# A change to a kernel

A Trainium2 kernel in raw Bass. Each change is traced through the code before it is run; then its result is given, and at the end why.

## The inputs

From the reference program:

~~~python
kernel_name = 'mk_hybrid_d1_jaxref_r8_95f911'
~~~

The reference program's inputs, by name, type and shape:

~~~text
L0_attn_a_x: float32 [2, 1024, 128]
L0_attn_a_W_kv_down: float32 [128, 128]
L0_attn_a_W_k_up: float32 [128, 128]
L0_attn_a_W_v_up: float32 [128, 128]
L0_attn_a_W_q: float32 [128, 128]
L0_attn_a_W_q_rope: float32 [128, 32]
L0_attn_a_W_k_rope: float32 [128, 32]
L0_attn_a_W_o: float32 [128, 128]
L0_attn_b_qkv_weights: float32 [128, 384]
L0_ffn_router_w: float32 [8, 128]
L0_ffn_w1: float32 [8, 128, 512]
L0_ffn_b1: float32 [8, 512]
L0_ffn_w2: float32 [8, 512, 128]
L0_ffn_b2: float32 [8, 128]
~~~

## The kernel

This version passes the check below. Parts that the changes do not touch are left out, as marked.

~~~python
from contextlib import ExitStack
import concourse.bass as bass
import numpy as np
from concourse import mybir
ALU = mybir.AluOpType
ACT = mybir.ActivationFunctionType
AX = mybir.AxisListType
F32 = mybir.dt.float32
BF16 = mybir.dt.bfloat16
I32 = mybir.dt.int32
F32R = mybir.dt.float32r
P = 128
B, T, D = 2, 1024, 128
NT = B * T // P
NH, HD, DR = 16, 8, 32
CH = 512
NCH = B * T // CH
# ... lines 18 to 20 left out
CAPACITY = max(1, int(T * 2.0 / NE) + 1)
EPS = 1e-5
GUESS = float(0x5F3759DF)
GH = 4
NG = NH // GH
GROUPS = B * NG
VW = 32
QSLOT, KSLOT = (0, 0, 1), (0, 1, 0)
NBUF = 3
WAYS, STRIP = 4, 64
KB, MB = len(QSLOT) * HD, STRIP - 1
R2 = len(QSLOT) * DR
M0 = R2 + len(QSLOT) * HD
NEG = -1.0e30
QT = T // P
# ... lines 36 to 71 left out
TURN = [(j, len(PIECES[c])) for j, (n, c) in enumerate(HALVES)]
# ... lines 73 to 87 left out
    at = order.index(TURN[0]) + 1 + EARLY
# ... lines 89 to 134 left out
    at = [u for u, _, what, q in EVENTS if what == "gate"]
# ... lines 136 to 159 left out
def rope_new(n):
    return n < NBUF or n // NG != (n - NBUF) // NG
def rope_load(n):
    return rope_new(n) and n % NG == 0
# ... lines 164 to 175 left out
def constants(nc, ctx, m, a):
    sem = lambda name: ctx.enter_context(nc.semaphore(name))
    made, loaded = sem("c_made"), sem("c_loaded")
    turned = sem("c_turned")
    with ExitStack() as local:
# ... lines 181 to 186 left out
        with nc.Block() as block:
# ... lines 188 to 209 left out
            def _(act):
# ... lines 211 to 214 left out
                for i, src in enumerate((a["W_q_rope"], a["W_k_rope"])):
                    act.dma_start(m.w_rope[:, i, 0, :], src).then_inc(m.weights_in, 16)
                    act.dma_start(m.w_rope[:, i, 1, :].rearrange("p (s r) -> p s r", s=2)[:, 0, :],
                                  src[:, DR // 2:DR]).then_inc(m.weights_in, 16)
                    act.dma_start(m.w_rope[:, i, 1, :].rearrange("p (s r) -> p s r", s=2)[:, 1, :],
                                  src[:, 0:DR // 2]).then_inc(m.weights_in, 16)
# ... lines 221 to 261 left out
def chunk_norm_vector(dve, m, s, c):
    for t in chunk_tiles(c):
        dve.tensor_scalar(m.xn[:, t, :], m.x[:, t, :], m.mv[:, t, 0:1], m.sc[:, 2, t:t + 1],
                          ALU.subtract, ALU.mult).then_inc(s.xn_by_vector, 1)
def chunk_join(dve, m, s, c):
    rows = slice(c * TPC, (c + 1) * TPC)
    s.link(dve, dve.tensor_tensor(m.x[:, rows, :], m.x[:, rows, :], m.attn[:, rows, :], ALU.add))
class NormSemaphores:
    def __init__(self, sem, by_vector):
        self.chain, self.scaled = sem("norm"), sem("scaled")
        self.xn_by_act, self.xn_by_vector = sem("xn_by_act"), sem("xn_by_vector")
        self.by_vector = by_vector
        self.by_act = [c for c in range(NCH) if c not in by_vector]
        self.count = 0
    def mark(self, instruction):
        instruction.then_inc(self.chain, 1)
        self.count += 1
        return self.count
    def link(self, dve, instruction):
        dve.wait_ge(self.chain, self.mark(instruction))
    def wait_xn(self, pe, t):
        c, i = divmod(t, TPC)
        if c in self.by_vector:
            pe.wait_ge(self.xn_by_vector, self.by_vector.index(c) * TPC + i + 1)
        else:
            pe.wait_ge(self.xn_by_act, self.by_act.index(c) * TPC + i + 1)
class Memory:
    pass
IDLE = {"project": {"a": 0, "b": 36}, "attend": {"a": 34, "b": 10}, "piece": 2, "sum": 8, "turn": [(24, 0, 8, 0), (4, 4, 22, 0)],
        "logits": [(4, 4, 3, 3), (4, 4, 3, 3)]}
def keep_busy(pe, m, to, count):
    for _ in range(count):
        pe.matmul(to.rearrange("p (a w) -> p a w", a=2), m.ident_b[:, :], m.mask_s[:, :, :], start=True, stop=True,
                  skip_group_check=True)
def load_group(eng, m, kind, n, loaded, sides="kq"):
    if kind == "b":
        for side, t in ((side, {"k": m.k2, "q": m.q2}[side][n % WAYS]) for side in sides):
            for h in range(GH):
                at = h % 2 * STRIP
                eng.dma_start(t[at:at + KB, h // 2, :].bitcast(F32),
                              m.scratch[side][n, :, :, h * T:(h + 1) * T].rearrange("s d t -> (s d) t")
                              ).then_inc(loaded[n % WAYS], 16)
        return
    for side, t in ((side, {"k": m.k2, "q": m.q2}[side][n % NBUF]) for side in sides):
        if n and rope_load(n):
            eng.dma_start(t[0:R2, 0, :].bitcast(F32),
                          m.scratch["r"][n // NG, "qk".index(side), :, :, :].rearrange("s d t -> (s d) t")
                          ).then_inc(loaded[n % NBUF], 16)
        eng.dma_start(t[R2:M0, :, :].bitcast(F32), m.scratch[side][n, :, :, :].rearrange("s d (h t) -> (s d) h t", h=GH)
                      ).then_inc(loaded[n % NBUF], 16)
class Stage:
    pass
def project_stage(nc, ctx, m, a, kind, sb, loaded):
    k = f"p{kind}"
    sem = lambda name: ctx.enter_context(nc.semaphore(f"{k}_{name}"))
    s = NormSemaphores(sem, [0])
    turned, xt_ready = sem("turned"), sem("xt_ready")
    mm, copied, split = sem("mm"), sem("copied"), sem("split")
    chain, first, ones_set = sem("chain"), sem("first"), sem("ones_set")
    stored_q, stored_k = ([sem(f"stored_{side}{b}") for b in range(B)] for side in "qk")
    latent = kind == "a"
    if latent:
        rope_in, tab_in = [sem(f"rope_in_{side}") for side in "qk"], sem("tab_in")
        fuse_mm, fused = sem("fuse_mm"), sem("fused")
    per = 3 if latent else 2
    xn_ps, one_ps, q_ps, k_ps, v_ps = m.banks[:, 0:2, :], m.banks[:, 2, :], m.banks[:, 3, :], m.banks[:, 4, :], m.banks[:, 5, :]
    q_hl, k_hl = m.q_hl, m.k_hl
    wq = sb("wq", [P, D], F32)
    if latent:
        wk, wv, wr, w_kv_t = (sb(f"w{n}", [P, D], F32) for n in ("k", "v", "r", "kv_t"))
        r_ps = [m.banks[:, 6 + i, :] for i in range(2)]
        rot_all, tab_all = sb("rot", [P, 2, CH], F32), sb("tab", [P, 2, T], F32R)
        turns, rot, tab = rot_all[:, 0, :], rot_all[0:2 * DR, 1, :], tab_all[:, 0, :].bitcast(F32)
# ... lines 335 to 341 stand in the diff
    by_row = lambda w: w.rearrange("p (g h d) -> p g d h", g=NG, h=GH)
    def k_dst(c, part):
        if latent:
            return k_hl[:, part, c * CH:(c + 1) * CH]
        b, s0, n = c * CH // T, (c * CH % T) // HD, CH // HD
        return k_hl[:, part, b * T:(b + 1) * T].rearrange("p (b s) -> p b s", b=HD)[:, :, s0:s0 + n]
    def k_src():
        return k_ps if latent else k_ps.rearrange("p (s b) -> p b s", b=HD)
    def vector(dve):
        link = chainer(dve, chain)
        link(dve.tensor_copy(as_rows(wq[:, :]), by_row(m.w_q[:, :] if latent else m.w_qkv[:, 0:D])))
        chunk_measure(dve, m, s, 0)
        chunk_measure(dve, m, s, 1)
        chunk_scale(dve, m, s, 0, 2)
        dve.wait_ge(s.scaled, 2)
        chunk_norm_vector(dve, m, s, 0)
        chunk_measure(dve, m, s, 2)
        chunk_measure(dve, m, s, 3)
        chunk_scale(dve, m, s, 2, 2)
        for c in range(NCH):
            tok = slice(c * CH, (c + 1) * CH)
            dve.wait_ge(first, 2 * c + 1)
            dve.tensor_tensor(q_hl[:, 1, tok], q_ps, q_hl[:, 0, tok].bitcast(F32), ALU.subtract
                              ).then_inc(split, 1)
            dve.wait_ge(first, 2 * c + 2)
            dve.tensor_tensor(k_dst(c, 1), k_src(), k_dst(c, 0).bitcast(F32), ALU.subtract).then_inc(split, 1)
            if latent:
                dve.wait_ge(mm, n_mm * c + 3)
                if c == 0:
                    dve.wait_ge(tab_in, 16)
                pos = slice(c * CH % T, c * CH % T + CH)
                link(dve.tensor_tensor(turns, r_ps[c % 2], tab[:, pos], ALU.mult))
                link(dve.tensor_tensor(rot, turns[0:2 * DR, :], turns[2 * DR:, :], ALU.add))
# ... lines 375 to 384 stand in the diff
            act.wait_ge(fuse_mm, 1)
            act.activation(w_kv_t[:, :], one_ps[:, 0:P], ACT.Copy).then_inc(fused, 1)
            for sw in range(2):
                act.activation(wr[:, 2 * sw * DR:(2 * sw + 1) * DR], m.w_rope[:, 0, sw, :], ACT.Copy).then_inc(fused, 1)
            act.wait_ge(fuse_mm, 2)
            act.activation(as_rows(wk[:, :]), by_row(one_ps[:, P:2 * P]), ACT.Copy).then_inc(fused, 1)
            act.activation(wv[:, :], one_ps[:, 2 * P:3 * P], ACT.Copy).then_inc(fused, 1)
            for sw in range(2):
                act.activation(wr[:, (2 * sw + 1) * DR:(2 * sw + 2) * DR], one_ps[:, 3 * P + sw * DR:3 * P + (sw + 1) * DR],
                               ACT.Copy).then_inc(fused, 1)
        def take(c):
            act.wait_ge(turned, c + 1)
            act.activation(m.xt[:, c * CH:(c + 1) * CH], xn_ps[:, c % 2, :], ACT.Copy).then_inc(xt_ready, 1)
        take(0)
        chunk_norm(act, m, s, 1, 2)
        for c in range(NCH):
            tok = slice(c * CH, (c + 1) * CH)
            base = n_mm * c
            act.wait_ge(mm, base + 1)
            act.activation(q_hl[:, 0, tok], q_ps, ACT.Copy).then_inc(first, 1)
            if c + 2 < NCH:
                chunk_norm(act, m, s, c + 2, 4)
            act.wait_ge(mm, base + 2)
# ... lines 408 to 416 stand in the diff
    def tensor(pe):
        def turn(c):
            for i in range(TPC):
                s.wait_xn(pe, c * TPC + i)
                if c >= 2 and i == 0:
                    pe.wait_ge(xt_ready, c - 1)
                last = pe.transpose(xn_ps[:, c % 2, i * P:(i + 1) * P], m.xn[:, c * TPC + i, :], m.ident[:, :])
            last.then_inc(turned, 1)
        if latent:
            pe.transpose(one_ps[:, 0:P], m.w_kv[:, :], m.ident[:, :]).then_inc(fuse_mm, 1)
            pe.wait_ge(fused, 1)
            for at, w in ((1, m.w_k), (2, m.w_v)):
                pe.matmul(one_ps[:, at * P:(at + 1) * P], w_kv_t[:, :], w[:, :], start=True, stop=True)
            pe.matmul(one_ps[:, 3 * P:3 * P + 2 * DR], w_kv_t[:, :], m.w_rope[:, 1, :, :].rearrange("p s r -> p (s r)"),
                      start=True, stop=True).then_inc(fuse_mm, 1)
        keep_busy(pe, m, one_ps[:, 0:2 * P], IDLE["project"][kind])
        turn(0)
        for c in range(NCH):
            tok = slice(c * CH, (c + 1) * CH)
            pe.wait_ge(xt_ready, c + 1)
            xt = m.xt[:, tok]
            if c:
                pe.wait_ge(split, per * (c - 1) + 1)
            if c == 0:
                pe.wait_ge(chain, 1)
                if latent:
                    pe.wait_ge(fused, 7)
            pe.matmul(q_ps, wq[:, :], xt,
                      start=True, stop=True).then_inc(mm, 1)
            if c + 1 < NCH:
                turn(c + 1)
            if c:
                pe.wait_ge(split, per * (c - 1) + 2)
            pe.matmul(k_ps, wk[:, :] if latent else m.w_qkv[:, D:2 * D], xt, start=True, stop=True).then_inc(mm, 1)
            if latent:
                if c >= 2:
                    pe.wait_ge(split, per * (c - 1))
                pe.matmul(r_ps[c % 2], wr[:, :], xt, start=True, stop=True).then_inc(mm, 1)
            if c:
                pe.wait_ge(copied, c)
            for i in range(TPC):
                last = pe.matmul(v_ps[:, i * P:(i + 1) * P], m.xt[:, c * CH + i * P:c * CH + (i + 1) * P],
                                 wv[:, :] if latent else m.w_qkv[:, 2 * D:3 * D], start=True, stop=True)
            last.then_inc(mm, 1)
    def gpsimd(pool):
        if latent:
            link = chainer(pool, ones_set)
            for par in range(2):
# ... lines 465 to 470 stand in the diff
            for q, k in zip(m.q2, m.k2):
                link(pool.memset(q[:, :, :].bitcast(F32), 0.0))
                link(pool.memset(k[:, :, :].bitcast(F32), 1.0))
    def store_q(sp, b, groups, done):
        for g in groups:
            for s, part in enumerate(QSLOT):
                sp.dma_start(m.scratch["q"][b * NG + g, s, :, :].rearrange("d (h t) -> (d h) t", h=GH),
                             q_hl[g * GH * HD:(g + 1) * GH * HD, part, b * T:(b + 1) * T].bitcast(F32)
                             ).then_inc(done, 16)
    def store_k(sp, b, groups, done):
        for g in groups:
            rows = k_hl[g * GH * HD:(g + 1) * GH * HD, :, b * T:(b + 1) * T].bitcast(F32)
            for s, part in enumerate(KSLOT):
                to = m.scratch["k"][b * NG + g, s, :, :]
                if latent:
                    sp.dma_start(to.rearrange("d (h t) -> (d h) t", h=GH), rows[:, part, :]).then_inc(done, 16)
                else:
                    sp.dma_start(to.rearrange("b (p s) -> p b s", p=GH * HD),
                                 rows[:, part, :].rearrange("p (b s) -> p b s", b=HD)).then_inc(done, 16)
    def store_r(sp, b, done):
        if latent:
            for s in range(len(QSLOT)):
                for i, part in enumerate((QSLOT[s], KSLOT[s])):
                    sp.dma_start(m.scratch["r"][b, i, s, :, :],
                                 r_hl[DR * i:DR * (i + 1), part, b * T:(b + 1) * T].bitcast(F32)).then_inc(done, 16)
    def sync(sp):
        if latent:
            for i, t in enumerate(m.k2):
# ... lines 499 to 513 stand in the diff
        store_q(sp, 0, range(1, NG), stored_q[0])
        if latent:
            sp.wait_ge(split, per * NCH)
            store_r(sp, 1, stored_r)
            store_q(sp, 1, range(NG // 2), stored_q[1])
    def first_keys(act):
        store_k(act, 0, range(1, NG), stored_k[0])
        if latent:
            store_q(act, 1, range(NG // 2, NG), stored_q[1])
    def second_group(sp):
        sp.wait_ge(stored_q[0], 16 * stores_q[0])
        sp.wait_ge(stored_k[0], 16 * stores_k[0])
        if not latent:
            sp.wait_ge(ones_set, 2 * WAYS)
        load_group(sp, m, kind, 1, loaded)
    def second_batch(sp):
        if not latent:
            sp.wait_ge(split, per * NCH)
            store_q(sp, 1, range(NG), stored_q[1])
        store_k(sp, 1, range(NG), stored_k[1])
    stage = Stage()
    stage.vector, stage.scalar, stage.tensor, stage.gpsimd, stage.sync = vector, scalar, tensor, gpsimd, sync
    stage.stored_q, stage.stores_q, stage.stored_k, stage.stores_k = stored_q, stores_q, stored_k, stores_k
    if latent:
        stage.free, stage.rope_in, stage.stored_r = (rot_all, tab_all), rope_in, stored_r
    stage.copied, stage.split, stage.splits = copied, split, per * NCH
    stage.first_keys, stage.second_group, stage.second_batch = first_keys, second_group, second_batch
    return stage
def attention_stage(nc, ctx, m, a, kind, sb, loaded, before, norm):
    k = f"t{kind}"
    latent = kind == "a"
    sem = lambda name: ctx.enter_context(nc.semaphore(f"{k}_{name}"))
    scale = float(1.0 / np.sqrt(HD + DR)) if latent else float(1.0 / np.sqrt(HD))
    NH2 = len(HALVES)
    RING = RINGS[kind]
    m_in = [sem(f"m_in{i}") for i in range(2)]
    v_ready = sem("v_ready")
    st_ready, exp_done, pv_done = sem("st_ready"), sem("exp_done"), sem("pv_done")
    ring_ready, ring_done = sem("ring_ready"), sem("ring_done")
    masked = sem("masked")
    if latent:
        rope_set, near_rope, far_rope = sem("rope_set"), sem("near_rope"), sem("far_rope")
    diagonal = lambda c, s: 4 * c <= SETS[c][s][0]
    masks_before = lambda i, s: GH * (3 * i + s - 4 * HALVES[i][1])
    m_joined, o_copied, o_chain = sem("m_joined"), sem("o_copied"), sem("o_chain")
    q2, k2, vg = m.q2, m.k2, m.vg
    if latent:
        pt = [t[:, i, :].rearrange("p (h w) -> p h w", h=GH).bitcast(F32) for t in (m.q_hl, m.k_hl) for i in range(2)]
    else:
        pt = [sb(f"pt_{i}", [P, GH, CH], F32) for i in range(NPT)]
    mearly = [sb(f"mearly_{i}", [P, GH, TPC], F32) for i in range(2)]
    mlate = [sb(f"mlate_{i}", [P, GH, 2 * TPC], F32) for i in range(2)]
    mjoin = [sb(f"mjoin_{i}", [P, GH, TPC], F32) for i in range(2)]
    mt = [sb(f"mt_{i}", [GH * TPC, P], F32R) for i in range(2)]
    ot = sb("ot", [P, CH], F32)
    rsum = [sb(f"rsum_{i}", [P, TPC, GH], F32) for i in range(2)]
    st = [m.banks[:, i, :] for i in range(NST)]
    mx = [m.banks[:, NST + 2 * i:NST + 2 * i + 2, :] for i in range(2)]
    o_ps = m.banks[:, 7, :]
    if latent:
        raw, parts = before.free
        raw_in, parts_out, parted, part_chain = [[sem(f"{n}{i}") for i in range(2)] for n in ("raw_in", "parts_out")] + [sem("parted"), sem("part_chain")]
    m_in_count = lambda j: 16 * GH * (j // 2 + 1)
    late = {j: sum(1 for n, c in HALVES[:j + 1] if c == 1) for j in range(NH2)}
    def head_rows(t, n, h, columns, with_max):
        if latent:
            return t[n % NBUF][0:M0 + with_max, h, columns]
        at = h % 2 * STRIP
        return t[n % WAYS][at:at + MB + with_max, h // 2, columns]
    def m_rows(eng, j, heads=range(GH)):
        n, c = HALVES[j]
        eng.wait_ge(ring_done, RING[TURN[j]] + 1)
        for h in heads:
            columns = slice(c * CH, (c + 1) * CH)
            at = h % 2 * STRIP + MB
            row = q2[n % NBUF][M0:M0 + 1, h, columns] if latent else q2[n % WAYS][at:at + 1, h // 2, columns]
            eng.dma_start(row.rearrange("o (q t) -> o q t", t=P).bitcast(F32),
# ... lines 591 to 594 left out
                     parts[:, w % 2, :].rearrange("p (i n) -> p i n", i=2).bitcast(F32)).then_inc(parts_out[w % 2], 16)
    def matrix_in(sp, w):
        e = w // 2
        to = raw[:, w % 2, :]
        if w % 2 == 0:
            sp.dma_start(to, a["w1"][e, :, :]).then_inc(raw_in[w % 2], 16)
        else:
            sp.dma_start(to.rearrange("p (j d) -> p j d", j=HB), a["w2"][e, :, :].rearrange("(j p) d -> p j d", p=P)
                         ).then_inc(raw_in[w % 2], 16)
    def sync(sp):
        m_rows(sp, 0, range(0, GH, 2))
        before.second_group(sp)
        if latent:
            before.second_batch(sp)
        for i, (n, c) in enumerate(HALVES):
            if i + 1 < NH2:
                m_rows(sp, i + 1)
            if i == 0 and latent:
                sp.wait_ge(before.stored_k[1], 16 * before.stores_k[1])
                load_group(sp, m, kind, 2, loaded)
                sp.wait_ge(before.stored_q[1], 16 * before.stores_q[1])
            if i == 0 and not latent:
                before.second_batch(sp)
                load_group(sp, m, kind, 2, loaded)
                load_group(sp, m, kind, 3, loaded)
                sp.wait_ge(before.stored_q[1], 16 * before.stores_q[1])
                sp.wait_ge(before.stored_k[1], 16 * before.stores_k[1])
            if i == LAST[n] and n + (NBUF if latent else WAYS) < GROUPS:
                sp.wait_ge(st_ready, UNIT0[i + 1])
                if latent and rope_load(n + NBUF):
                    sp.wait_ge(before.stored_r, 16 * 2 * len(QSLOT))
                load_group(sp, m, kind, n + (NBUF if latent else WAYS), loaded)
            if latent and i == 0:
                for w in range(2):
                    matrix_in(sp, w)
            if latent and c == 1:
                for w in range(2):
                    matrix_out(sp, 2 * n + w)
                for w in range(2 if n + 1 < NE else 0):
                    matrix_in(sp, 2 * (n + 1) + w)
        if latent:
            for i in range(2):
                sp.wait_ge(parts_out[i], 16 * NE)
    def gpsimd(pool):
        def spread_rope(n, side, h):
            all_t = q2 if side == "q" else k2
            source = all_t[(n if rope_load(n) else n // NG * NG) % NBUF]
            pool.tensor_copy(all_t[n % NBUF][0:R2, h, :], source[0:R2, 0, :]).then_inc(rope_set, 1)
        def copy_v(n):
            b, g = n // NG, n % NG
            pool.wait_ge(before.copied, NCH // B * (b + 1))
            if n >= 2:
                pool.wait_ge(pv_done, SET0[LAST[n - 2] + 1])
            pool.tensor_copy(vg[n % 2][:, :, :, 0:HD],
                             m.v[:, b * QT:(b + 1) * QT, g * GH * HD:(g + 1) * GH * HD]
                             .rearrange("p t (h d) -> p t h d", h=GH)).then_inc(v_ready, 1)
        def mask(i, s, h):
            n, c = HALVES[i]
            pool.wait_ge(exp_done, UNIT0[i] + s * GH + h + 1)
            block = pt[(SET0[i] + s) % NPT][:, h, :]
            if len(SETS[c][s]) == 2:
                both = block.rearrange("p (a w) -> p a w", a=4)[:, 0:4:3, :]
                pool.affine_select(out=both, in_=both, compare_op=ALU.is_ge, fill=0.0, base=0,
                                   pattern=[[0, 2], [1, P]], channel_multiplier=-1).then_inc(masked, 1)
            else:
                pool.affine_select(out=block[:, 0:P], in_=block[:, 0:P], compare_op=ALU.is_ge, fill=0.0, base=0,
                                   pattern=[[1, P]], channel_multiplier=-1).then_inc(masked, 1)
        def part(w):
            high, low = (parts[:, w % 2, i * HID:(i + 1) * HID] for i in range(2))
            pool.wait_ge(raw_in[w % 2], 16 * (w // 2 + 1))
            if w >= 2:
                pool.wait_ge(parts_out[w % 2], 16 * (w // 2))
            pool.tensor_copy(high, raw[:, w % 2, :]).then_inc(part_chain, 1)
# ... lines 668 to 679 stand in the diff
                for h in range(GH):
                    spread_rope(n, "k", h)
                    spread_rope(n, "q", h)
                if n == 1:
                    copy_v(1)
        else:
            copy_v(1)
        for i, (n, c) in enumerate(HALVES):
            new = {LAST[g] + 1: g + NBUF for g in range(GROUPS - NBUF)}.get(i, 0) if latent else 0
            heads = range(GH - rope_copies(new), GH)
            if new and heads:
                if rope_load(new):
                    pool.wait_ge(loaded[new % NBUF], 16 * loads_of(kind, new))
                else:
                    pool.wait_ge(st_ready, UNIT0[LAST[new - NBUF] + 1])
                for h in heads:
                    spread_rope(new, "k", h)
            if latent and c == 1:
                for w in range(2):
                    part(2 * n + w)
            for s in range(4 * c, 4 * c + 3):
                for h in range(GH):
                    mask(i, s, h)
                for h in heads:
                    if min(GH - 1 - h, 2) == s - 4 * c:
                        spread_rope(new, "q", h)
            if i == LAST[n] and n + 2 < GROUPS:
                copy_v(n + 2)
    def tensor(pe):
        def slot(key):
            at = RING[key]
            if at >= 2:
                pe.wait_ge(ring_done, at - 1)
            return mx[at % 2]
        def max_piece(j, x):
            n, c = HALVES[j]
            if x == 0 and j == FIRST[n]:
                pe.wait_ge(loaded[n % (NBUF if latent else WAYS)], 16 * loads_of(kind, n))
                if latent and n == 0:
                    pe.wait_ge(near_rope, 2)
                elif latent and rope_new(n):
                    pe.wait_ge(rope_set, 2 * sum(rope_copies(g) for g in range(n + 1)))
            if latent and (j, x) == (0, 2):
                pe.wait_ge(far_rope, 2 * (GH - 2))
            to = slot((j, x))
            for products, masks in PIECES[c][x][0]:
                for h, q, k0, w, bank, col in products:
                    last = pe.matmul(to[:, bank, col:col + w], head_rows(q2, n, h, slice(q * P, (q + 1) * P), 0),
                                     head_rows(k2, n, h, slice(k0, k0 + w), 0), start=True,
                                     stop=k0 + w != (q + 1) * P, skip_group_check=True)
                for bank, col, apart in masks:
                    if apart == 256:
                        out = to[:, bank, :].rearrange("p (a w) -> p a w", a=2)[:, :, col:col + P]
                    elif apart == P:
                        out = to[:, bank, col:CH].rearrange("p (a w) -> p a w", w=P)
                    else:
                        out = to[:, bank, col:col + P].rearrange("p (a w) -> p a w", w=P)
                    last = pe.matmul(out, m.ident_b[:, :], m.mask_s[:, 0:2 if apart else 1, :],
                                     start=False, stop=True, skip_group_check=True)
            last.then_inc(ring_ready, 1)
        def turn_m(j):
            n, c = HALVES[j]
            if c == 0:
                pe.wait_ge(ring_done, RING[j, len(PIECES[0]) - 1] + 1)
            else:
                pe.wait_ge(m_joined, late[j])
            to = slot(TURN[j])
            src = mearly[j % 2] if c == 0 else mjoin[j % 2]
            pe.transpose(to[0:GH * TPC, 0, 0:P], src[:, :, :].rearrange("p h q -> p (h q)"),
                         m.ident[:, :]).then_inc(ring_ready, 1)
        def turn_o(i):
            pe.wait_ge(o_copied, i + 1)
            to = slot(("o", i))
            for t in range(TPC):
                last = pe.transpose(to[:, 0, t * P:(t + 1) * P], ot[:, t * P:(t + 1) * P], m.ident[:, :])
            last.then_inc(ring_ready, 1)
        def score_unit(i, v):
            n, c = HALVES[i]
            s, h = divmod(v, GH)
            u = UNIT0[i] + v
            if v == 0:
                pe.wait_ge(m_in[i % 2], m_in_count(i))
            if u >= NST:
                pe.wait_ge(exp_done, u - NST + 1)
            for key, q0, w, col in set_tiles(c, s)[0]:
                last = pe.matmul(st[u % NST][:, col:col + w], head_rows(k2, n, h, slice(key * P, (key + 1) * P), 1),
                                 head_rows(q2, n, h, slice(c * CH + q0, c * CH + q0 + w), 1),
                                 start=True, stop=True, skip_group_check=True)
            last.then_inc(st_ready, 1)
        def values(i, s):
            n, c = HALVES[i]
            pe.wait_ge(exp_done, UNIT0[i] + (s + 1) * GH)
            if diagonal(c, s):
                pe.wait_ge(masked, masks_before(i, s) + GH)
            if s == 0:
                pe.wait_ge(v_ready, n + 1)
                if i:
                    pe.wait_ge(o_copied, i)
            for key, q0, w, col in set_tiles(c, s)[0]:
                for h in range(GH):
                    last = pe.matmul(o_ps[VW * h:VW * (h + 1), q0:CH], vg[n % 2][:, key, h, :],
                                     pt[(SET0[i] + s) % NPT][:, h, col:col + w], start=(key == 0),
                                     stop=(s == len(SETS[c]) - 1), skip_group_check=True)
            last.then_inc(pv_done, 1)
        def pieces(u):
            for j, x in BESIDE[u]:
                if (j, x) == TURN[j]:
                    turn_m(j)
                else:
                    max_piece(j, x)
                if u < 0:
                    keep_busy(pe, m, st[0][:, 0:2 * P], IDLE["piece"])
        pe.wait_ge(before.split, before.splits)
        pe.wait_ge(before.copied, NCH)
        keep_busy(pe, m, st[0][:, 0:2 * P], IDLE["attend"][kind])
        pieces(-1)
        for i, (n, c) in enumerate(HALVES):
            for v in range(NU[i]):
                score_unit(i, v)
                for w in (v,) if latent else (v - 1, v)[:v % 2 * 2]:
                    pieces(UNIT0[i] + w)
                    if w == TURN_O[kind] and i:
                        turn_o(i - 1)
                if v % GH == GH - 1:
                    for s in BURST[kind][c][v // GH]:
                        if s < 0 and i:
                            values(i - 1, s + len(SETS[HALVES[i - 1][1]]))
                        elif s >= 0:
                            values(i, s)
        for s in (-2, -1):
            values(NH2 - 1, s + len(SETS[HALVES[NH2 - 1][1]]))
        turn_o(NH2 - 1)
    def scalar(act):
        def copy_o(i):
            act.wait_ge(pv_done, SET0[i + 1])
            if i:
# ... lines 816 to 822 stand in the diff
        if latent:
            act.wait_ge(before.split, before.splits)
        before.first_keys(act)
        m_rows(act, 0, range(1, GH, 2))
        for b in range(B if latent else 0):
            act.wait_ge(before.stored_q[b], 16 * before.stores_q[b])
        for i, (n, c) in enumerate(HALVES):
            for v in range(NU[i]):
                s, h = divmod(v, GH)
                u, at, cols = UNIT0[i] + v, SET0[i] + s, set_tiles(c, s)[1]
                act.wait_ge(st_ready, u + 1)
                if h == 0 and at >= NPT:
                    act.wait_ge(pv_done, at - NPT + 1)
                if latent and h == 0 and at == NPT // 2:
                    for b in range(B):
                        act.wait_ge(before.stored_k[b], 16 * before.stores_k[b])
                act.activation(pt[at % NPT][:, h, 0:cols], st[u % NST][:, 0:cols], ACT.Exp,
                               scale=scale).then_inc(exp_done, 1)
                if v == COPY_O[kind] and i:
                    copy_o(i - 1)
        copy_o(NH2 - 1)
    def vector(dve):
        def take_max(j, x):
            n, c = HALVES[j]
            at = RING[j, x]
            dve.wait_ge(ring_ready, at + 1)
            rows = (mearly if c == 0 else mlate)[j % 2]
            for how, col, w, h, q in PIECES[c][x][1]:
                src = mx[at % 2][:, :, col:col + w]
                if how == "two":
                    dst = rows[:, h:h + 2, q]
                else:
                    src = mx[at % 2][:, :, :].rearrange("p b (a w) -> p b a w", a=2)
                    dst = rows[:, :, q].rearrange("p (a b) -> p b a", a=2)
                last = dve.tensor_reduce(dst, src, AX.X, ALU.max, negate=True)
            last.then_inc(ring_done, 1)
        def join(j):
            dve.wait_ge(ring_done, RING[j, len(PIECES[1]) - 1] + 1)
            dve.tensor_tensor(mjoin[j % 2][:, :, :], mlate[j % 2][:, :, 0:TPC], mlate[j % 2][:, :, TPC:],
                              ALU.min).then_inc(m_joined, 1)
        def copy_m(j):
            at = RING[TURN[j]]
            dve.wait_ge(ring_ready, at + 1)
            if j >= 2:
                dve.wait_ge(m_in[j % 2], m_in_count(j - 2))
            dve.tensor_copy(mt[j % 2][:, :], mx[at % 2][0:GH * TPC, 0, 0:P]).then_inc(ring_done, 1)
        def normalise(i):
            n, c = HALVES[i]
            b, g = n // NG, n % NG
            at = RING["o", i]
            dve.wait_ge(ring_ready, at + 1)
            turned = mx[at % 2][:, 0, :].rearrange("p (i h w) -> p i h w", i=TPC, h=GH)
            dve.reciprocal(rsum[i % 2][:, :, :], turned[:, :, :, HD]).then_inc(o_chain, 1)
            dve.wait_ge(o_chain, i + 1)
            dst = m.attn[:, b * QT + c * TPC:b * QT + (c + 1) * TPC, g * GH * HD:(g + 1) * GH * HD]
            each = rsum[i % 2][:, :, :].rearrange("p i (h o) -> p i h o", o=1).to_broadcast([P, TPC, GH, HD])
            dve.tensor_tensor(dst.rearrange("p t (h d) -> p t h d", h=GH), turned[:, :, :, 0:HD], each,
                              ALU.mult).then_inc(ring_done, 1)
        def pieces(u):
            for j, x in BESIDE[u]:
                if (j, x) == TURN[j]:
                    copy_m(j)
                else:
                    take_max(j, x)
# ... lines 887 to 893 stand in the diff
            if i == NH2 - 1 and not latent:
                dve.wait_ge(ring_done, RING["o", LAST[NG - 1]] + 1)
                for c in range(NCH // B):
                    chunk_join(dve, m, norm, c)
                    chunk_measure(dve, m, norm, c)
                chunk_scale(dve, m, norm, 0, NCH // B)
                dve.wait_ge(norm.scaled, NCH // B)
                for c in range(NCH // B):
                    chunk_norm_vector(dve, m, norm, c)
            for v in range(NU[i]):
                pieces(UNIT0[i] + v)
                if v == TURN_O[kind] and i:
                    normalise(i - 1)
        if not latent:
            dve.wait_ge(ring_done, RING["o", NH2 - 2] + 1)
            chunk_join(dve, m, norm, 3)
            chunk_measure(dve, m, norm, 3)
        normalise(NH2 - 1)
    stage = Stage()
    stage.vector, stage.scalar, stage.tensor, stage.gpsimd, stage.sync = vector, scalar, tensor, gpsimd, sync
    return stage
def project_and_attend(nc, ctx, m, a, kind, norm):
    loaded = [ctx.enter_context(nc.semaphore(f"loaded_{kind}{i}")) for i in range(NBUF if kind == "a" else WAYS)]
    with ExitStack() as local:
        sb = lambda name, shape, dt: local.enter_context(nc.sbuf_tensor(f"{kind}_{name}", shape, dt))
        shape, count = ([P, GH, T], NBUF) if kind == "a" else ([P, GH // 2, T], WAYS)
        m.q2, m.k2 = [[sb(f"{side}2_{i}", shape, F32R) for i in range(count)] for side in "qk"]
        m.q_hl, m.k_hl = sb("q_hl", [P, 2, B * T], F32R), sb("k_hl", [P, 2, B * T], F32R)
        m.banks = local.enter_context(nc.psum_tensor(f"{kind}_banks", [P, 8, CH], F32))
        project = project_stage(nc, ctx, m, a, kind, sb, loaded)
        attend = attention_stage(nc, ctx, m, a, kind, sb, loaded, project, norm)
        with nc.Block() as block:
            @block.sync
            def _(sp):
                project.sync(sp)
                attend.sync(sp)
            @block.gpsimd
            def _(pool):
                project.gpsimd(pool)
                attend.gpsimd(pool)
            @block.tensor
            def _(pe):
                project.tensor(pe)
                attend.tensor(pe)
            @block.scalar
            def _(act):
                project.scalar(act)
                attend.scalar(act)
            @block.vector
            def _(dve):
                project.vector(dve)
                attend.vector(dve)
def feed_forward_stage(nc, ctx, m, a, k, sb, banks, out, norm):
    sem = lambda name: ctx.enter_context(nc.semaphore(f"f{k}_{name}"))
    projected, last_layer = k == 0, k == 1
    attn_turned, attn_copied, attn_mm = sem("attn_turned"), sem("attn_copied"), sem("attn_mm")
    chain = sem("chain")
    order = (0, 1, 2, 3) if projected else (0, 1, 3, 2)
    place = {c: i for i, c in enumerate(order)}
    turned, x_taken, x_split = sem("turned"), sem("x_taken"), sem("x_split")
    logits_ready, exp_done, scored = sem("logits_ready"), sem("exp_done"), sem("scored")
    rows_turned, count_ready, total_ready = sem("rows_turned"), sem("count_ready"), sem("total_ready")
    h_mm, gelu_done, h_high, h_low = sem("h_mm"), sem("gelu_done"), sem("h_high"), sem("h_low")
    y_mm, kept, gated = sem("y_mm"), sem("kept"), sem("gated")
    gates_out, sum_ready, sum_turned, finished = sem("gates_out"), sem("sum_ready"), sem("sum_turned"), sem("finished")
    peak, e_x, total, score = sb("peak", [P, NT]), sb("e", [P, NT, NE]), sb("total", [P, NT]), sb("score", [P, NT, NE])
    rows = sb("rows", [P, P])
    trial, drop = sb("trial", [P, 1], I32), sb("drop", [P, 1], I32)
    above, count, totals = sb("above", [P, P]), sb("count", [P, 2], BF16), sb("totals", [P, 2])
    tied, rank, need, take = sb("tied", [P, P]), sb("rank", [P, P]), sb("need", [P, 1]), sb("take", [P, P])
    gate_rows = sb("gate_rows", [P, P])
    xr = [sb(f"xr_{i}", [P, B * T], F32R) for i in range(2)]
    w1r, w2r = [[sb(f"w{w}r_{i}", [P, 2, HID], F32R) for i in range(2)] for w in (1, 2)]
# ... lines 967 to 984 left out
    def sync(sp):
        def matrix(e, w, to):
# ... lines 987 to 991 left out
            sp.dma_start(to[e % 2][:, :, :].bitcast(F32), m.scratch["w"][e, w, :, :, :]).then_inc(m.w_in[w][e % 2], 16)
# ... lines 993 to 1171 left out
    def vector(dve):
# ... lines 1173 to 1176 left out
        def split(c):
# ... lines 1178 to 1184 left out
        def gate(q):
# ... lines 1186 to 1192 left out
            to = total_t[:, chunk(c)]
            part = to if first <= q < first + NCH else scaled[n % 2][:, :]
            dve.scalar_tensor_tensor(out=part, in0=source, scalar=m.b2_t[:, q // NCH:q // NCH + 1], in1=spread[n % NGS],
# ... lines 1196 to 1199 left out
            add = dve.tensor_tensor(to, to, part, ALU.add)
# ... lines 1201 to 1208 left out
        if projected:
# ... lines 1210 to 1217 left out
            for c in order:
                split(c)
        else:
# ... lines 1221 to 1225 left out
            for c in order:
                split(c)
# ... lines 1228 to 1303 left out
def block_kernel(nc, a, out):
    with ExitStack() as ctx:
# ... lines 1306 to 1309 left out
        m.xt = sb("xt", [P, B * T])
# ... lines 1311 to 1323 left out
        m.w_rope = sb("w_rope", [P, 2, 2, DR])
# ... lines 1325 to 1328 left out
        m.vg = [sb(f"vg_{i}", [P, T // P, GH, VW]) for i in range(2)]
        m.weights_in = ctx.enter_context(nc.semaphore("weights_in"))
        m.scratch = {n: nc.dram_tensor(f"scratch_{n}", (GROUPS, len(QSLOT), HD, GH * T), F32).ap()
                     for n in "qk"}
        m.scratch["r"] = nc.dram_tensor("scratch_r", (B, 2, len(QSLOT), DR, T), F32).ap()
        m.scratch["gate"] = nc.dram_tensor("scratch_gate", (NT, NE, P), F32).ap()
        m.scratch["w"] = nc.dram_tensor("scratch_w", (NE, 2, P, 2, HID), F32).ap()
# ... lines 1336 to 1347 left out
def tables():
    inv = (1.0 / np.float32(10000.0) ** (np.arange(0, DR, 2, dtype=np.float32) / np.float32(DR))).astype(np.float32)
    angle = np.outer(np.arange(T, dtype=np.float32), inv).astype(np.float32).T
# ... lines 1351 to 1355 left out
    same = (expert[:, None] == expert[None, :]) & (batch[:, None] == batch[None, :])
# ... lines 1357 to 1362 left out
def kernel(**inputs):
# ... lines 1364 to 1372 left out
    out = nc.dram_tensor("out_0", (B, T, D), F32, kind="ExternalOutput").ap()
# ... lines 1374 to 1376 left out
~~~

## The check

Each version is built for the chip and then run in the instruction-level simulator with its race detector on. The run must end, and the outputs must be finite and agree with the reference within bounds. A version can fail by a data race, a semaphore race, a deadlock, NaN or inf, wrong values, a read of memory that it has not written, or a refusal by the build. The simulator fills memory that was never written with NaN and refuses most reads of bytes that still belong to an earlier tile.

## Change 1, to the kernel above

~~~diff
--- before.py
+++ after.py
@@ -335,7 +335,7 @@
         r_hl = m.q2[2][0:2 * DR, :, :].rearrange("p (i b) t -> p i (b t)", i=2)
     n_mm = 4 if latent else 3
     parts = len(KSLOT)
-    stores_q = [len(QSLOT) * (NG - 1), len(QSLOT) * (NG + 1)]
+    stores_q = [len(QSLOT) * NG, len(QSLOT) * NG]
     stored_r = sem("stored_r") if latent else None
     stores_k = [parts * (NG - 1), parts * (NG + 1)]
     as_rows = lambda w: w.rearrange("p (g d h) -> p g d h", g=NG, h=GH)
@@ -375,10 +375,9 @@
                 link(dve.tensor_copy(r_hl[:, 0, tok], rot))
                 dve.tensor_tensor(r_hl[:, 1, tok], rot, r_hl[:, 0, tok].bitcast(F32), ALU.subtract
                                   ).then_inc(split, 1)
-    def rope_rows(eng, i, to, slots):
+    def rope_rows(pool, i, to, slots):
         for s, part in enumerate(slots):
-            eng.dma_start(to[DR * s:DR * (s + 1), 0, :].bitcast(F32),
-                          r_hl[DR * i:DR * (i + 1), part, 0:T].bitcast(F32)).then_inc(rope_in[i], 16)
+            pool.tensor_copy(to[DR * s:DR * (s + 1), 0, :], r_hl[DR * i:DR * (i + 1), part, 0:T]).then_inc(rope_in[i], 1)
     def scalar(act):
         if latent:
             act.dma_start(tab, a["rope"].rearrange("k p t -> (k p) t")).then_inc(tab_in, 16)
@@ -408,9 +407,6 @@
             act.activation(k_dst(c, 0), k_src(), ACT.Copy).then_inc(first, 1)
             if c + 1 < NCH:
                 take(c + 1)
-            if latent and c == 2:
-                act.wait_ge(split, 2 * per)
-                rope_rows(act, 1, m.k2[0], KSLOT)
             act.wait_ge(mm, n_mm * (c + 1))
             act.activation(m.v[:, c * TPC:(c + 1) * TPC, :],
                            v_ps.rearrange("p (t n) -> p t n", t=TPC), ACT.Copy).then_inc(copied, 1)
@@ -465,6 +461,9 @@
                 link(pool.memset(m.vg[par][:, :, :, :], 0.0))
             for par in range(2):
                 link(pool.memset(m.vg[par][:, :, :, HD:HD + 1], 1.0))
+            pool.wait_ge(split, 2 * per)
+            rope_rows(pool, 1, m.k2[0], KSLOT)
+            rope_rows(pool, 0, m.q2[0], QSLOT)
         else:
             link = chainer(pool, ones_set)
             pool.wait_ge(s.scaled, NCH)
@@ -499,15 +498,12 @@
                 sp.dma_start(t[M0:M0 + 1, :, :].rearrange("o h (q t) -> o (h q) t", t=P).bitcast(F32), m.ones[0:GH * QT, :]
                              ).then_inc(loaded[i], 16)
         sp.wait_ge(split, per + 1)
-        store_q(sp, 0, [0], stored_q[1])
+        store_q(sp, 0, [0], stored_q[0])
         sp.wait_ge(split, per + 2)
         store_k(sp, 0, [0], stored_k[1])
-        if latent:
-            sp.wait_ge(split, 2 * per)
-            rope_rows(sp, 0, m.q2[0], QSLOT)
-        else:
+        if not latent:
             sp.wait_ge(ones_set, 2)
-        sp.wait_ge(stored_q[1], 16 * len(QSLOT))
+        sp.wait_ge(stored_q[0], 16 * len(QSLOT))
         load_group(sp, m, kind, 0, loaded, "q")
         sp.wait_ge(stored_k[1], 16 * len(KSLOT))
         load_group(sp, m, kind, 0, loaded, "k")
@@ -668,12 +664,13 @@
             pool.wait_ge(part_chain, w + 1)
             pool.tensor_tensor(low, raw[:, w % 2, :], high.bitcast(F32), ALU.subtract).then_inc(parted, 1)
         if latent:
-            pool.wait_ge(before.rope_in[1], 16 * len(KSLOT))
+            pool.wait_ge(before.rope_in[1], len(KSLOT))
+            pool.wait_ge(before.rope_in[0], len(QSLOT))
             for h in range(2, GH):
                 pool.tensor_copy(k2[0][0:R2, h, :], k2[0][0:R2, 0, :]).then_inc(far_rope, 1)
         copy_v(0)
         if latent:
-            pool.wait_ge(before.rope_in[0], 16 * len(QSLOT))
+            pool.wait_ge(before.rope_in[0], len(QSLOT))
             for n in range(1, NBUF):
                 if n == 2:
                     pool.wait_ge(before.stored_r, 16 * 2 * len(QSLOT))
@@ -816,7 +813,7 @@
                 act.wait_ge(ring_ready, RING["o", i - 1] + 1)
             act.activation(ot[:, :], o_ps, ACT.Copy).then_inc(o_copied, 1)
         if latent:
-            act.wait_ge(before.rope_in[0], 16 * len(QSLOT))
+            act.wait_ge(before.rope_in[0], len(QSLOT))
             for h in range(1, GH):
                 act.activation(q2[0][0:R2, h, :], q2[0][0:R2, 0, :].bitcast(F32), ACT.Copy
                                ).then_inc(near_rope if h == 1 else far_rope, 1)
@@ -887,7 +884,7 @@
                     if HALVES[j][1] == 1 and x == len(PIECES[1]) - 1:
                         join(j)
         if latent:
-            dve.wait_ge(before.rope_in[1], 16 * len(KSLOT))
+            dve.wait_ge(before.rope_in[1], len(KSLOT))
             dve.tensor_copy(k2[0][0:R2, 1, :], k2[0][0:R2, 0, :]).then_inc(near_rope, 1)
         pieces(-1)
         for i in range(NH2):
~~~

### Trace

1. The hunks, in order.
 - `stores_q` goes from [9, 15] to [12, 12].
 - `rope_rows` turns from DMAs adding 16 into Pool `tensor_copy`s adding 1 to `rope_in[i]`. They read `r_hl` (inside `q2[2]`) and write rows 0..95 of `k2[0]` or `q2[0]`, h = 0.
 - The ACT loop loses, at c == 2, a wait on `split` and the `k2[0]` copies.
 - The Pool project code gains `wait_ge(split, 2 * per)` and both `rope_rows` calls.
 - The SP project code moves group 0's q store to `stored_q[0]`, and loses the latent `split` wait and the `q2[0]` copies.
 - Attention's Pool, ACT and DVE waits on `rope_in` become 3 instead of 48, and Pool waits on both.

2. Do the `stored_q` totals match? For b = 0, `store_q(sp, 0, [0], stored_q[0])` gives 3 DMAs, and `store_q(sp, 0, range(1, NG), stored_q[0])` gives 9. That is 12 × 16 = 192. For b = 1 in latent mode, SP stores groups 0 and 1 (6 DMAs) and ACT stores 2 and 3 (6), making 192. In kind b, `second_batch` stores range(4), which is 12 DMAs. All waits but `sp.wait_ge(stored_q[0], 16 * len(QSLOT))` use `16 * stores_q[...]` = 192, so each of them needs every increment.

3. Can `sp.wait_ge(stored_q[0], 16 * len(QSLOT))`, which is 48, be met by other increments? The nine further DMAs on `stored_q[0]` are issued by SP itself after that wait, and no other engine increments it. The Trainium skill warns that two DMAs sharing a semaphore can satisfy a partial count early. Here 48 is the complete sum of the only three DMAs issued by then, so all three have landed. The `stored_k[1]` wait has the same shape and is unaltered.

4. SP without `wait_ge(split, 2 * per)`. The removed wait was for 6. Next comes `store_q(sp, 0, range(1, NG), ...)`, reading `q_hl` columns 0..1023, parts 0 and 1. With per = 3, `split` rises in DVE order: q0 = 1, k0 = 2, r0 = 3, q1 = 4, k1 = 5, r1 = 6. The surviving `wait_ge(split, per + 2)` is for 5, so q of chunk 1 (4) is complete. Part 0 is ACT's, and DVE waited on `first` before reading it. `store_r(sp, 1, ...)` retains `wait_ge(split, per * NCH)`, that is 12. The later `matrix_in` writes into `rot_all` also follow that 12. Nothing here depended on 6.

5. ACT without its wait at c == 2. What follows in the loop writes `q_hl` and `k_hl` of chunk 3, `m.v` and `xt`. None is a location that splits 1..6 release. Attention's ACT code has `act.wait_ge(before.split, before.splits)`, 12, ahead of `first_keys`, which covers `k_hl` and `q_hl`. The removal exposes no access.

6. The new Pool reads. `r_hl[:, part, 0:T]` is `q2[2][0:64, 2 * part, :]`. Pool waits for 6. Part 0 for chunks 0 and 1 is written by `link(dve.tensor_copy(r_hl[:, 0, tok], rot))`, whose completion DVE itself awaits before the third split instruction. Part 1 is that split instruction. Both are therefore in place at 6. Chunks 2 and 3 write columns 1024..2047, which are the middle indices 1 and 3 of `q2[2]`, disjoint from 0 and 2.

7. The new Pool writes. Slots s = 0, 1, 2 land at partitions 0..31, 32..63 and 64..95. `load_group` at n = 0 writes 96..119 only, since `if n and rope_load(n)` is false; the ones row is at 120. No other writer touches rows 0..95 of h = 0 before attention, and the memsets of `q2`/`k2` are in the `else` branch.

8. Is the operand legal? Both sides are F32R [32, 1024] in SBUF, with no PSUM. For i = 1 the source starts at 32 and destinations at 0, 32 and 64, so data moves between quadrants. The skill says core k works on its own 16 partitions for ordinary compute; it does not state a ban on input and output starting at different multiples of 32. DVE in this kernel takes such a shift (`turns[2 * DR:, :]` into rows from 0), but a Pool example is not printed. Some doubt over the builder remains, though no printed line refuses it. F32R copies on Pool occur already in `spread_rope`.

9. Pool after Pool. The skill says consecutive Pool instructions are not a barrier between cores. The readers are the k2[0] far copies and `spread_rope`, preceded by `wait_ge(before.rope_in[1], 3)` and `wait_ge(before.rope_in[0], 3)`. Each semaphore gets exactly three increments, one per slot, so each wait needs all three. The six copies themselves have disjoint destinations, and none reads another's output.

10. Could Pool later overwrite `r_hl` too early? `spread_rope(2, ...)` writes `q2[2][0:96]` after `wait_ge(before.stored_r, 96)`, matching store_r's 2 × 3 DMAs. Pool's own reads of batch 0 were closed by the `rope_in` waits. DVE's last write there precedes split 12, which precedes `store_r`.

11. The other consumers. ACT awaits `rope_in[0]` at 3, then copies h = 1 (near) and 2, 3 (far). DVE awaits `rope_in[1]` at 3, then copies k h = 1. PE waits `near_rope` at 2, needing both engines, so h = 0 is ordered transitively as well. `far_rope` totals 2 from Pool plus 2 from ACT, which is the awaited 4. `loaded` never counted group 0's rope rows, so `loads_of` keeps its meaning.

12. Can it deadlock? Pool stalls at split 6. The DVE, PE and ACT project code for chunks 0 and 1 waits on `mm`, `first`, `xt_ready`, `copied`, `fused`, `tab_in` and others, none from Pool. In latent mode no printed line awaits `ones_set` besides Pool's chain. ACT's and DVE's attention waits for `rope_in` come after all project work. No cycle forms.

13. Weighing. Counts, orderings and regions all close. The riskiest new access is Pool's quadrant-shifting copy out of `r_hl`. Its ordering is closed by `pool.wait_ge(split, 2 * per)` and its consumers by the waits for three. The only residue is a possible refusal of the partition shift on Pool. The forecast is a pass.

Verdict before the run: it passes the check (chance of passing: 85 in 100).

### Result

The version passed the check.

## Why change 1 passed

A near version failed with a data race:

~~~text
RaceCondition: Serialization hazard (Pool instruction with Q7 core 0 writing SBUF partitions 32-47 then Pool instruction with Q7 core 2 writing SBUF partitions 32-47): the earlier instruction is Pool instruction #20 and engine Pool is only synchronized with Pool instructions through #18 when the current instruction issues; two Q7 cores both reading, or both writing, the same 16 SBUF partitions at the same time can corrupt data and hang the Pool engine (seen on trn2 hardware). Make the Pool engine wait for the earlier instruction's completion before it issues the current one.
Earlier instruction:
[cut]
~~~

From that version to this one:

~~~diff
--- before.py
+++ after.py
@@ -336,5 +336,5 @@
     n_mm = 4 if latent else 3
     parts = len(KSLOT)
-    stores_q = [len(QSLOT) * (NG - 1), len(QSLOT) * (NG + 1)]
+    stores_q = [len(QSLOT) * NG, len(QSLOT) * NG]
     stored_r = sem("stored_r") if latent else None
     stores_k = [parts * (NG - 1), parts * (NG + 1)]
@@ -499,10 +499,10 @@
                              ).then_inc(loaded[i], 16)
         sp.wait_ge(split, per + 1)
-        store_q(sp, 0, [0], stored_q[1])
+        store_q(sp, 0, [0], stored_q[0])
         sp.wait_ge(split, per + 2)
         store_k(sp, 0, [0], stored_k[1])
         if not latent:
             sp.wait_ge(ones_set, 2)
-        sp.wait_ge(stored_q[1], 16 * len(QSLOT))
+        sp.wait_ge(stored_q[0], 16 * len(QSLOT))
         load_group(sp, m, kind, 0, loaded, "q")
         sp.wait_ge(stored_k[1], 16 * len(KSLOT))
@@ -666,4 +666,5 @@
         if latent:
             pool.wait_ge(before.rope_in[1], len(KSLOT))
+            pool.wait_ge(before.rope_in[0], len(QSLOT))
             for h in range(2, GH):
                 pool.tensor_copy(k2[0][0:R2, h, :], k2[0][0:R2, 0, :]).then_inc(far_rope, 1)
~~~

The place most likely to break is the hand-over on Pool from `rope_rows` to the far copies of `k2[0]`. `rope_rows` copies 32 partitions at a time to starts 0, 32 and 64. Q7 cores are counted from the operand's start, so in the slot at 32 core 0 writes partitions 32-47. The far copy `pool.tensor_copy(k2[0][0:R2, h, :], ...)` starts at 0, so there core 2 writes 32-47. The tensors differ; the partitions do not.

Ahead of the far copies the near version waited only on `rope_in[1]`, which covers the three k copies. The message says Pool was synchronized through #18 when the later instruction issued, with #20 the earlier writer. Likely #18 is the last k copy and #20 the q copy at 32; the later instruction is then the first far copy. The instruction listing is cut.

`pool.wait_ge(before.rope_in[0], len(QSLOT))` ahead of the far copies makes all three q copies complete first. Among the six copies only cores 0 and 1 work. Core 0 always has the lower 16 partitions of a 32-partition block and core 1 the upper, so no two cores share the same 16 partitions.

The deciding rule, two cores reading or both writing the same 16 partitions, comes from the message. The skill supplies the related fact that consecutive Pool instructions are no barrier between cores.

On a chip. No chip run of this version is shown, and a pass in the simulator leaves that open.

The trace in hindsight. The forecast was right, but its reasons closed only part of the risk. Step 9 decided it: it named both `rope_in` waits before the far copies, which is the closing line, yet used them for reads of copied data. Its ground that the six copies have disjoint destinations is true, but it tests addresses, not which Q7 core serves which partitions. The hazard between `q2[0]` copies and `k2[0]` copies, on different tensors, was never asked. Step 8 brought up the partition shift and left only a doubt over a build refusal; the result settles that this build accepts it. The recounted numbers (192, 48, 12, 3, 4) agree with the code. Step 5 is wrong in one detail: it lists `xt` among the writes that follow the removed wait, but `take(3)` stands before that wait and c == 3 takes nothing; its conclusion does not depend on it. Steps 6 and 12 lean on `chainer`, whose body is left out.

To carry over. When DMAs become Pool copies whose operands start at different partitions, map each Q7 core from the operand's start. Check that a wait or an explicit drain on Pool covers the earlier copies before an instruction in which a different core writes the same 16 partitions that they write, or reads the same 16 partitions that they read, even in another tensor.
